# Two-branch cross-attention with split-precision matmuls and an output projection

A Trainium2 kernel in raw Bass, and a series of changes to it. Each change is traced through the code, then its result is given.

The kernel runs four stages in turn: `project` builds queries, keys and values, `tokens` handles a second attention over a few context tokens, `attend` runs the main attention for `G` = 16 heads, and `output` applies the output projection. On the main attention path operands are split into a high and a low part, and matmuls sum the three largest products. In `attend` the PE writes scores and value sums to PSUM, ScalarE takes the exponentials, VectorE and Pool form the low parts, and SP moves head data from DRAM scratch into rotating SBUF buffers. A score tile takes two matmul passes: the first uses `keys_a` and `queries_a`, and the second uses `keys_b` and `queries_b`, where row `SHIFT` pairs a one with the negated maximum. Every order between engines and DMAs comes from explicit semaphores such as `kb_ones`, `qkb_in`, `v_in`, `s_full` and `pv_done`.

## The inputs

The reference program's inputs, by name, type and shape:

~~~text
x: float32 [2, 1024, 640]
ctx_768: float32 [2, 2048, 384]
L0_xattn_Wq: float32 [640, 640]
L0_xattn_Wk: float32 [384, 640]
L0_xattn_Wv: float32 [384, 640]
L0_xattn_Wq_ca: float32 [4, 640]
L0_xattn_Wk_ca: float32 [384, 640]
L0_xattn_Wv_ca: float32 [384, 640]
L0_xattn_Wout: float32 [640, 640]
L0_xattn_b_out: float32 [640]
~~~

## The kernel

This version passes the check below. Parts that the changes do not touch are left out, as marked.

~~~python
from contextlib import ExitStack
from dataclasses import dataclass
from typing import Callable
import concourse.bass as bass
from concourse import mybir
import numpy as np
F32 = mybir.dt.float32
F32R = mybir.dt.float32r
ALU = mybir.AluOpType
ACT = mybir.ActivationFunctionType
AX = mybir.AxisListType.X
P = 128
B, SQ, HID = 2, 1024, 640
SKV, CD, NT = 2048, 384, 4
SK = SKV - NT
NH = 8
D = HID // NH
SCALE = float(D) ** -0.5
MC, KC = HID // P, CD // P
HT = NH * NT
K3 = 3 * HT
CH = 512
HALF = HID // 2
KT = SKV // P
LASTK = SK - (KT - 1) * P
ST = SQ // P
G = B * NH
DA = D + 1
LO_A = P - D
LO_B = D - LO_A
SHIFT = D + LO_B
RING = 5
MAX_FROM = 6
PB = 4
PF = 3
NA = 3
MXN = ST * SKV // CH
STEPS = MXN + 1
PHASE = 512
FIRST_PIECES = (2, 3, 2, 3, 3, 2, 3, 3, 2, 3, 3, 3)
EARLY = 4
POOL_T = (4, 9, 14)
SPLIT_AT = 1
SLOTS = (1, 0, 2, 3)
FOLD_AT = {0: (0, 1, 2), 1: (3, 4, 5), 2: (6, 7), 3: (8, 9)}
GROUPS_AT = {("q", 1): (0, 1, 2, 3, 4), ("k", 2): (0, 2, 4), ("v", 2): (1, 4, 7), ("k", 3): (1,)}
def gather_index():
    return np.linspace(0, CD - 1, SQ).astype(np.int64)
def token_row(h):
    return 32 * (h % 4) + 16 * (h // 4)
def quarter(h):
    return slice(32 * (h % 4), 32 * (h % 4 + 1))
def products(a, b):
    return ((a[0], b[0]), (a[0], b[1]), (a[1], b[0]))
# ... lines 55 to 61 left out
class Scope:
    def __init__(self, nc, stack, sems):
        self.nc, self.stack, self.sems = nc, stack, sems
    def sb(self, name, shape, dt=F32):
        return self.stack.enter_context(self.nc.sbuf_tensor(name, shape, dt))
    def place_before(self, name, shape, dt=F32):
        with self.nc.sbuf_tensor(name, shape, dt) as t:
            return t
    def place_row(self, *tensors):
        with ExitStack() as row:
            return [row.enter_context(self.nc.sbuf_tensor(*t)) for t in tensors]
    def align(self, name):
        free = -(-self.nc.sbuf_base // 32) * 32
        if free % PHASE:
            self.sb(name, [P, (PHASE - free % PHASE) // 4])
    def psum(self, name, shape, dt=F32):
        return self.stack.enter_context(self.nc.psum_tensor(name, shape, dt))
    def sem(self, name):
        return self.sems.enter_context(self.nc.semaphore(name))
class Heads:
    def __init__(self, s, spare, spare2, b1, eye, mrow):
        sb, sem = s.sb, s.sem
        self.a = [sb(f"a{r}", [P, SKV + SQ], F32R) for r in range(2)]
        self.b = [sb("b0", [P, SKV + SQ], F32R), b1]
        self.v_s = [self.value_pair(s, 0)]
        self.one = sb("one", [P, 1])
        self.mpart = sb("mpart", [P, 2, ST, SKV // CH])
        self.mtop = sb("mtop", [P, 2, ST])
        self.mneg = sb("mneg", [P, 2, ST], F32R)
        self.eye, self.mrow = eye, mrow
        self.qk_in = [sem(f"at_qk_in{r}") for r in range(NA)]
        self.qkb_in = [sem(f"at_qkb_in{p}") for p in range(2)]
        self.neg_in = [sem(f"at_neg_in{p}") for p in range(2)]
        self.v_in = [sem(f"at_v_in{p}") for p in range(2)]
        self.one_done, self.kb_ones = sem("at_one"), sem("at_kb_ones")
        self.mx_full, self.mx_done = sem("at_mx_full"), sem("at_mx_done")
        self.mtop_done, self.neg_done, self.eye_done = sem("at_mtop"), sem("at_neg"), sem("at_eye")
        self.o_raw = [spare2[0:DA, 0:SQ], spare[0:DA, 0:SQ]]
        self.den = [None, sb("den1", [P, ST])]
        self.rden = [None, sb("rden1", [P, ST])]
        self.rbc = spare[0:D, SQ:2 * SQ]
        self.o_act = sem("at_o_act")
        self.den_in = [sem(f"at_den_in{p}") for p in range(2)]
        self.rden_done = [sem(f"at_rden{p}") for p in range(2)]
        self.rden_out, self.rbc_in, self.norm_done = sem("at_rden_out"), sem("at_rbc_in"), sem("at_norm")
        self.hs_out = [sem(f"at_hs_out{p}") for p in range(2)]
        self.s_full, self.e_done, self.ph_done = sem("at_s_full"), sem("at_exp"), sem("at_ph")
        self.pv_done = sem("at_pv")
    @staticmethod
    def value_pair(s, p):
        return s.sb(f"v{p}", [P, 2, KT, DA], F32R)
    def second(self, s):
        s.align("small_pad")
        self.a.append(s.sb("a2", [P, SKV + SQ], F32R))
        self.v_s.append(self.value_pair(s, 1))
        self.den[0], self.rden[0] = s.sb("den0", [P, ST]), s.sb("rden0", [P, ST])
    def keys_a(self, g):
        return self.a[g % NA][:, 0:SKV]
    def queries_a(self, g):
        return self.a[g % NA][:, SKV:SKV + SQ]
    def keys_b(self, g):
        return self.b[g % 2][:, 0:SKV]
    def queries_b(self, g):
        return self.b[g % 2][:, SKV:SKV + SQ]
    def fill_ones(self, pool, p):
        pool.memset(self.keys_b(p)[3 * 32:SHIFT + 1, :].bitcast(F32), 1.0).then_inc(self.kb_ones, 1)
    def load_a(self, sp, scratch, g):
        r = lambda off, n: bass.ds(g * D + off, n)
        f = lambda x: x.bitcast(F32)
        qa, ka = self.queries_a(g), self.keys_a(g)
        for dst, src in (
            (f(qa[0:D, :]), scratch["qh"][r(0, D), :]),
            (f(qa[D:P, :]), scratch["qh"][r(0, LO_A), :]),
            (f(ka[0:D, :]), scratch["kh"][r(0, D), :]),
            (f(ka[D:P, :]), scratch["kl"][r(0, LO_A), :]),
        ):
            sp.dma_start(dst, src).then_inc(self.qk_in[g % NA], 16)
    def load_b(self, sp, scratch, g):
        r = lambda off, n: bass.ds(g * D + off, n)
        f = lambda x: x.bitcast(F32)
        qb, kb = self.queries_b(g), self.keys_b(g)
        for dst, src in (
            (f(qb[0:D, :]), scratch["ql"][r(0, D), :]),
            (f(qb[D:SHIFT, :]), scratch["qh"][r(LO_A, LO_B), :]),
            (f(kb[0:D, :]), scratch["kh"][r(0, D), :]),
            (f(kb[D:SHIFT, :]), scratch["kl"][r(LO_A, LO_B), :]),
        ):
            sp.dma_start(dst, src).then_inc(self.qkb_in[g % 2], 16)
    def load_v(self, sp, scratch, g):
        for i, src in enumerate((scratch["vh"], scratch["vl"])):
            sp.dma_start(self.v_s[g % 2][:, i].rearrange("p t d -> p (t d)").bitcast(F32), src[g, :, :]).then_inc(self.v_in[g % 2], 16)
    def a_loaded(self, pe, g):
        pe.wait_ge(self.qk_in[g % NA], (g // NA + 1) * 64)
    def shift(self, sp, g):
        p = g % 2
        sp.wait_ge(self.mx_done, (g + 1) * STEPS)
        sp.dma_start(self.queries_b(g)[SHIFT:SHIFT + 1, :].rearrange("o (t q) -> o t q", q=P).bitcast(F32),
                     self.mrow[:, p, :].bitcast(F32)).then_inc(self.neg_in[p], 16)
    def score_piece(self, pe, mx_ps, g, k):
# ... lines 161 to 194 left out
    def invert(self, dve, g):
        p = g % 2
        dve.wait_ge(self.den_in[p], (g // 2 + 1) * 16)
        dve.reciprocal(self.rden[p][:], self.den[p][:]).then_inc(self.rden_done[p], 1)
# ... lines 199 to 217 left out
    def put(self, eng, scratch, g):
        p = g % 2
        eng.wait_ge(self.norm_done, g + 1)
        eng.dma_start(scratch["hs"][g * D:(g + 1) * D, :], self.o_raw[p][0:D, :]).then_inc(self.hs_out[p], 16)
def project(nc, outer, kept, w, d, scratch):
    NS = SKV // CH
    NQ = SQ // CH
    with ExitStack() as stack:
# ... lines 226 to 274 left out
        NJ = len(jobs)
# ... lines 276 to 280 left out
        def read_ctx(c):
            return last["v", c] + 1 + NJ if c >= 0 else last["v", c + NS] + 1
        def read_x(c):
            return last["u", c] + 1 + NJ if c >= 0 else last["u", c + NQ] + 1
        NSP, NR = len(split_jobs), len(ring_jobs)
# ... lines 286 to 288 left out
        def gpsimd(pool):
            pool.sem_inc(ctx_lo, 3)
            pool.sem_inc(x_lo, 1)
            for b in range(B):
                for c in range(NS):
                    if b == 0 and c == 1:
                        pool.wait_ge(w_in[3], 16)
                    if b == 0 and c == 2:
                        pool.wait_ge(ctx0_lo, KC)
                    pool.wait_ge(ctx_lo, b * NS + c + 1)
                    if b or c:
                        pool.dma_start(ctx_f[c % 2][:], ctxT[:, b:b + 1, :, c * CH:(c + 1) * CH]
                                       ).then_inc(ctx_in[c % 2], 16)
                    if c < NQ and (b or c):
                        q = c
                        if b == 0:
                            pool.wait_ge(full, last["v", 0] + 1 + NJ)
                        pool.wait_ge(x_lo, b * NQ + q + 1)
                        pool.dma_start(x_f[:], xT[:, bass.ds(b, 1), :, q * CH:(q + 1) * CH]
                                       ).then_inc(x_in, 16)
                    if b == 0 and c == 0:
                        pool.wait_ge(wk_lo, KC)
                        pool.wait_ge(w_lo, 2)
                        pool.memset(v_t[:, 0, :, :, :, D:DA], 1.0).then_inc(v_ones, 1)
                        pool.wait_ge(v_ones, 1)
                        pool.memset(v_t[:, 1, :, :, :, D:DA], 0.0).then_inc(v_ones, 1)
                    if b == 0 and c == 1:
                        pool.wait_ge(w_lo, 3)
                        pool.dma_start(ca_raw[:].rearrange("p (b n) -> p b n", b=B),
                                       d["ca_rows"].rearrange("b k n -> k b n")).then_inc(ca_in, 16)
            pool.wait_ge(ca1_done, NH)
            pool.wait_ge(top_done, 2 * B)
            shift_tokens(pool, kept, ca1, B - 1)
        def sync(sp):
            for k in range(KC):
                sp.dma_start(stages[0][1][:, k, :], d["wk"][k * P:(k + 1) * P, :]).then_inc(wk_in[k], 16)
            for n, (name, stage) in list(enumerate(stages))[1:]:
                sp.dma_start(stage, d[name].rearrange("(m p) n -> p m n", p=P)).then_inc(w_in[n], 16)
                if name == "wqca":
                    sp.dma_start(marks[:], d["marks"]).then_inc(marks_in, 16)
                    sp.dma_start(x_f[:], xT[:, 0:1, :, 0:CH]).then_inc(x0_in, 16)
            for b in range(B):
                nr = ns = 0
                for n, (kind, c, m) in enumerate(jobs):
                    if (b, kind, c, m) == (B - 1, "k", NQ, 0):
                        sp.wait_ge(full, b * NJ + read_x(NQ - 1))
                        sp.wait_ge(x_lo, B * NQ + 1)
                        sp.dma_start(kept["wqT"][:], d["wqT"].rearrange("(m p) n -> p m n", p=P)
                                     ).then_inc(kept["wqT_in"], 16)
                        x1 = d["x_ones"].rearrange("b (t p) (h d) -> b p t h d", p=P, d=DA)[B - 1]
                        for t in range(ST):
                            sp.dma_start(kept["xn1"][:, t], x1[:, t]).then_inc(kept["xn1_in"][t // 2], 16)
                        for name in ("wkca", "caT", "mask", "wvca"):
                            sp.dma_start(kept[name], d[name].rearrange("(m p) n -> p m n", p=P)
                                         ).then_inc(kept["small_in"], 16)
                    if kind in "kq":
                        hi, lo = ring[nr % RING]
                        to = scratch["kh"], scratch["kl"]
                        if kind == "q":
                            to = scratch["qh"], scratch["ql"]
                        at = (bass.ds(b * HID + m * P, P), slice(c * CH, (c + 1) * CH))
                        sp.wait_ge(hi_done, b * NSP + ns + 1)
                        sp.dma_start(to[0][at], hi[:].bitcast(F32)).then_inc(ring_out[nr % RING], 16)
                        sp.wait_ge(done, b * NJ + n + 1 + 8)
                        sp.dma_start(to[1][at], lo[:].bitcast(F32)).then_inc(ring_out[nr % RING], 16)
                        nr += 1
                    if kind in "kquv":
                        ns += 1
                    if kind == "v" and m[0] == CH // P - 1:
                        u = m[1]
                        if (b, c, u) == (0, 0, 0):
                            sp.wait_ge(v_ones, 2)
                        sp.wait_ge(done, b * NJ + n + 1 + 8)
                        some, at = bass.ds(b * NH + u * NH // 2, NH // 2), c * CH // P * DA
                        for i, to in enumerate((scratch["vh"], scratch["vl"])):
                            sp.dma_start(to[some, :, at:at + CH // P * DA].rearrange("h p n -> p h n"),
                                         v_t[:, i, u].rearrange("p h t d -> p h (t d)")
                                         ).then_inc(v_out[u], 16)
# ... lines 367 to 371 left out
            def split_ctx(b, c):
                act.wait_ge(ctx_in[c % 2], (b * (NS // 2) + c // 2 + c % 2) * 16)
                act.wait_ge(full, b * NJ + read_ctx(c - 2))
                act.activation(ctx_s[c % 2][0][:], ctx_f[c % 2][:, 0], ACT.Copy).then_inc(ctx_hi, 1)
# ... lines 376 to 382 left out
            def split_ca():
                act.wait_ge(ca_in, 16)
                act.activation(ca[:], ca_raw[:], ACT.Identity, scale=marks[:, 3:4]).then_inc(ca_hi, 1)
            def spread_ca(h):
                if h == 0:
                    act.wait_ge(ca_lo, 1)
                spread_tokens(act, kept, ca1, B - 1, h).then_inc(ca1_done, 1)
# ... lines 390 to 394 left out
            def split_w(n):
                name, stage = stages[n]
                act.wait_ge(w_in[n], 16)
                act.activation(w[name][0][:], stage, ACT.Copy).then_inc(w_hi, 1)
# ... lines 399 to 443 left out
        def vector(dve):
            def split_ctx(b, c):
                dve.wait_ge(ctx_hi, b * NS + c)
                hi, lo = ctx_s[c % 2]
                dve.tensor_tensor(lo[:], ctx_f[c % 2][:, 0], hi[:].bitcast(F32), ALU.subtract).then_inc(ctx_lo, 1)
            def split_x(b, q):
                dve.wait_ge(x_hi, b * NQ + q + 1)
                hi, lo = x_s
                dve.tensor_tensor(lo[:], x_f[:, 0], hi[:].bitcast(F32), ALU.subtract).then_inc(x_lo, 1)
            def split_ca():
                dve.wait_ge(ca_hi, 1)
                dve.scalar_tensor_tensor(out=ca[:], in0=ca_raw[:], scalar=marks[:, 4:5],
                                         in1=ca[:].bitcast(F32), op0=ALU.mult, op1=ALU.add).then_inc(ca_lo, 1)
# ... lines 457 to 471 left out
            def split_w(n):
                name, stage = stages[n]
                dve.wait_ge(w_hi, n)
                dve.tensor_tensor(w[name][1][:], stage, w[name][0][:].bitcast(F32),
                                  ALU.subtract).then_inc(w_lo, 1)
# ... lines 477 to 479 left out
            for b in range(B):
                nr = ns = 0
                for n, (kind, c, m) in enumerate(jobs):
# ... lines 483 to 516 left out
                    else:
                        hi, lo = ring[nr % RING]
                        dve.tensor_tensor(lo[:], bank[:], hi[:].bitcast(F32), ALU.subtract).then_inc(done, 1)
                        nr += 1
                    ns += 1
        def tensor(pe):
            def first_keys():
                for k in range(KC):
                    for i, (a, y) in enumerate(products(w["wk"], ctx_s[0])):
# ... lines 526 to 532 left out
                        for m in range(MC):
                            mm = pe.matmul(banks[m][:], a[:, k, m * P:(m + 1) * P], y[:, k, :],
                                           start=k == 0 and i == 0, stop=k == KC - 1 and i == 2)
                            if k == KC - 1 and i == 2:
                                mm.then_inc(full, 1)
            pe.sem_inc(done, 8)
            pe.sem_inc(full, NJ)
            for b in range(B):
                for n, (kind, c, m) in enumerate(jobs):
# ... lines 542 to 565 left out
                    for k in range(nk):
# ... lines 567 to 581 left out
                        for i, (a, y) in enumerate(pairs):
                            mm = pe.matmul(to, a, y, start=k == 0 and i == 0, stop=k == nk - 1 and i == 2)
                    mm.then_inc(full, 1)
        def written(eng):
            eng.wait_ge(full, (B + 1) * NJ)
            for i in range(RING):
                eng.wait_ge(ring_out[i], 32 + B * NR // RING * 32)
            for i in range(2):
                eng.wait_ge(v_out[i], B * NS * 32)
        def evicted(pe, left):
            pe.wait_ge(done, B * NJ + 8 - left)
        return Stage(sync, gpsimd, scalar, vector, tensor), written, evicted
def spread_tokens(act, kept, to, b, h):
    at = (b * 2 + h // 4) * CD
    return act.activation(to[:, h * CD:(h + 1) * CD], kept["ca"][:, at:at + CD].bitcast(F32), ACT.Copy,
                          scale=kept["marks"][:, 5 + h % 4:6 + h % 4])
# ... lines 598 to 603 left out
def tokens(nc, outer, kept, at, written, evicted, d, scratch):
    with ExitStack() as stack:
# ... lines 606 to 646 left out
        for c in range(KC):
            q = np.flatnonzero(idx // P == c)
            lo, hi = int(q[0]), int(q[-1]) + 1
            cuts = [lo, CH, hi] if lo < CH < hi else [lo, hi]
            spans += [(c, a, z) for a, z in zip(cuts, cuts[1:])]
        order = (1, 0)
        heads = [(b, h) for b in order for h in range(NH)]
        rows = lambda a: a.rearrange("(m p) n -> p m n", p=P)
        def maxima(k):
            k -= MAX_FROM * pairs
            return [k] if 0 <= k < STEPS else []
        def folded(n):
            return 4 * (n + 1) + (n >= NH) + 5 * (n > NH)
        def sync(sp):
            xv = d["x_ones"].rearrange("b (t p) (h d) -> b p t h d", p=P, d=DA)
            def values(b):
                for t in range(ST):
                    sp.dma_start(xn[b][:, t], xv[b, :, t]).then_inc(xn_in[b][t // 2], 16)
            written(sp)
            sp.dma_start(kept["wk2"][:], d["wk2_frame"]).then_inc(wk2_in, 16)
            sp.dma_start(eye_f[:], d["eye"]).then_inc(eye_in, 16)
            sp.wait_ge(wk2_full, 1)
            sp.dma_start(wout[:], rows(d["wout"])).then_inc(wout_in, 16)
            at.load_a(sp, scratch, 0)
            values(0)
            sp.wait_ge(kept["ca_lo"], 1)
            sp.dma_start(onehot_f, d["onehot"]).then_inc(oh_in, 16)
            sp.wait_ge(at.kb_ones, 1)
            at.load_b(sp, scratch, 0)
            at.load_v(sp, scratch, 0)
            at.load_a(sp, scratch, 1)
            sp.wait_ge(ca0_done, NH)
            shift_tokens(sp, kept, ca[0], 0)
            at.shift(sp, 0)
        def gpsimd(pool):
            written(pool)
            at.fill_ones(pool, 0)
            pool.wait_ge(at.kb_ones, 1)
            pool.memset(at.one[:], 1.0).then_inc(at.one_done, 1)
            pool.wait_ge(at.one_done, 1)
            pool.wait_ge(eye_in, 16)
            pool.tensor_tensor(at.eye[:], eye_f[:], at.one[:].to_broadcast([P, P]), ALU.mult).then_inc(at.eye_done, 1)
            pool.wait_ge(oh_in, 16)
            pool.tensor_tensor(onehot[:], onehot_f, at.one[:].to_broadcast([P, SQ]), ALU.mult).then_inc(oh_done, 1)
        def scalar(act):
            def raw_out(n):
                act.wait_ge(pv_done, (n + 1) * pairs)
                if n >= 2:
                    act.wait_ge(t_full, n - 1)
                act.activation(raw[n % 2][:], acc_ps[n % 2], ACT.Copy).then_inc(raw_done, 1)
            def exp2(i):
                b = order[i]
                act.wait_ge(d2_done, i + 1)
                act.activation(s2[:, b], s2[:, b], ACT.Exp, scale=SCALE).then_inc(e2_done, 1)
            def vw_out(k):
                b, u = divmod(k, 2)
                act.wait_ge(vw_full, k + 1)
                act.activation(kept["vw"][:, b, u * HALF:(u + 1) * HALF], f_ps[u][0:K3, 0:HALF],
                               ACT.Copy).then_inc(vw_hi, 1)
            def copy_gathered(i):
                b = order[i]
                act.wait_ge(g_full, i + 1)
                act.activation(kept["p2g"][:, b, :], s_ps[b][0:K3].rearrange("p u n -> p (u n)"),
                               ACT.Copy).then_inc(g_done, 1)
            for n, (b, h) in enumerate(heads):
                for j in range(pairs):
                    k = n * pairs + j
# ... lines 714 to 734 left out
            def chained(ins):
                steps[0] += 1
                ins.then_inc(step, 1)
                dve.wait_ge(step, steps[0])
# ... lines 739 to 749 left out
            def center(b):
                v = s2[:, b].rearrange("p c (h t) -> p (c h) t", t=NT)
                chained(dve.tensor_reduce(t2[:, b, :], v, AX, ALU.max))
                dve.tensor_tensor(v, v, t2[:, b, :, None].to_broadcast([P, KC * NH, NT]),
                                  ALU.subtract).then_inc(d2_done, 1)
# ... lines 755 to 808 left out
        def tensor(pe):
            def fold_tokens(group):
# ... lines 811 to 817 left out
                if m == MC - 1:
                    mm.then_inc(tok_full, 1)
            def fold_keys():
                pe.wait_ge(wqT_in, 16)
                pe.wait_ge(bd_done, 4 * B)
                for h in range(NH):
                    for m in range(MC):
                        mm = pe.matmul(f_ps[0][0:D, h * B * HT:(h + 1) * B * HT], wqT[:, m, h * D:(h + 1) * D],
                                       bd[0][:, m].rearrange("p b h t -> p (b h t)"),
                                       start=m == 0, stop=m == MC - 1)
                mm.then_inc(wk2_full, 1)
            def fold_values(b, u):
                pe.wait_ge(wout_in, 16)
                if b:
                    pe.wait_ge(vw_done, u + 1)
                for m in range(MC):
                    own = bd[1][:, m, b].rearrange("p r h t -> p (r h t)")
                    mm = pe.matmul(f_ps[u][0:K3, 0:HALF], own,
                                   wout[:, m, u * HALF:(u + 1) * HALF], start=m == 0, stop=m == MC - 1)
                mm.then_inc(vw_full, 1)
            def gather(i):
                b = order[i]
                pe.wait_ge(p2_done, i + 1)
                pe.wait_ge(e_done, total - 1 + (b == (total - 1) % 2))
                for c, a, z in spans:
                    mm = pe.matmul(s_ps[b][0:K3, a // CH, a % CH:a % CH + z - a],
                                   p2[:, b, c].rearrange("p r h t -> p (r h t)"),
                                   onehot[:, a:z], start=True, stop=True)
                mm.then_inc(g_full, 1)
            def scores(k):
                n, j = divmod(k, pairs)
                b, h = heads[n]
                if j == 0:
                    pe.wait_ge(ntop_in[b][h], 16)
                if k < 2:
                    evicted(pe, 4 - 2 * k)
                else:
                    pe.wait_ge(e_done, k - 1)
                for t in range(2):
                    st = 2 * j + t
                    mm = pe.matmul(s_ps[k % 2][:, t, 0:CD],
                                   kept["u"][:, b * SQ + st * P:b * SQ + (st + 1) * P],
                                   ca[b][:, h * CD:(h + 1) * CD], start=True, stop=True)
                mm.then_inc(s_full, 1)
            def token_scores(n):
                b, h = heads[n]
# ... lines 864 to 866 left out
                for c in range(KC):
                    mm = pe.matmul(t_ps[n % 2][:, c, :], raw[n % 2][:, c * P:(c + 1) * P],
                                   kept["wk2"][:, b, h, :], start=True, stop=True)
                mm.then_inc(t_full, 1)
            total = len(heads) * pairs
            scores(0)
            for k in range(total):
# ... lines 874 to 885 left out
                for t in range(2):
                    mm = pe.matmul(acc_ps[n % 2], xn[b][:, 2 * j + t, h, :], p1[k % 3][:, t, :],
                                   start=j == 0 and t == 0, stop=j == pairs - 1 and t == 1)
                mm.then_inc(pv_done, 1)
                for m in maxima(k):
                    if m == 0:
# ... lines 892 to 908 left out
        def folded_values(pe):
            pe.wait_ge(vw_done, 2 * B)
        def gathered(eng, n):
            eng.wait_ge(g_done, n)
        return Stage(sync, gpsimd, scalar, vector, tensor), folded_values, gathered
def pieces(n):
    if n < KT - EARLY:
        return [(1, k) for k in range(sum(FIRST_PIECES[:n]), sum(FIRST_PIECES[:n + 1]))]
    g, t = divmod(n + EARLY, KT)
    each = MXN // KT
    rows = [None, (g, MXN)] if t == 0 and g < G else []
    return rows + ([(g + 1, each * t + k) for k in range(each)] if g + 1 < G else [])
def attend(nc, outer, kept, at, wout, folded_values, gathered, d, scratch):
    assert sum(FIRST_PIECES) == MXN and len(FIRST_PIECES) == KT - EARLY
    with ExitStack() as stack:
        s = Scope(nc, stack, outer.sems)
        at.second(s)
        v_s, o_raw = at.v_s, at.o_raw
        wout_f = kept["ca_f"][:].rearrange("p (m n) -> p m n", m=MC)
        prob = kept["probs"]
        s.align("v1_pad")
        prob_hi = s.sb("prob_hi", [P, PB, SQ], F32R)
        prob_lo = s.sb("prob_lo", [P, PB, SQ], F32R)
        at.prob_hi = prob_hi
        ph, pl = [prob_hi[:, i] for i in range(PB)], [prob_lo[:, i] for i in range(PB)]
        wide = [s.psum(f"at_ps{i}", [P, 2, CH]) for i in range(4)]
        s_ps = [wide[i][:].rearrange("p u n -> p (u n)") for i in (0, 2)]
        mx_ps = [wide[1][:, i] for i in range(2)]
        o_ps = wide[3][0:DA].rearrange("p u n -> p (u n)")
        at.wide = wide
        s_full, e_done, ph_done, pv_done = at.s_full, at.e_done, at.ph_done, at.pv_done
        pl_dve, pl_pool = s.sem("at_pl_dve"), s.sem("at_pl_pool")
        wout_in, wout_hi, wout_lo = s.sem("at_wout_in"), s.sem("at_wout_hi"), s.sem("at_wout_lo")
        N = G * KT
        keys = lambda n: P if n % KT < KT - 1 else LASTK
        on_pool = [n % KT in POOL_T and n < N - KT for n in range(N)]
        def wait_low(eng, n):
            if on_pool[n]:
                eng.wait_ge(pl_pool, on_pool[:n + 1].count(True))
            else:
                eng.wait_ge(pl_dve, on_pool[:n + 1].count(False))
        def make_low(eng, n, sem):
            r = keys(n)
            eng.wait_ge(e_done, n + 1)
            eng.tensor_tensor(pl[n % PB][0:r, :], prob[n % PF][0:r, :], ph[n % PB][0:r, :].bitcast(F32),
                              ALU.subtract).then_inc(sem, 1)
        def sync(sp, prefetch):
            gathered(sp, B)
            sp.wait_ge(at.kb_ones, 2)
            at.load_b(sp, scratch, 1)
            at.load_a(sp, scratch, 2)
            at.load_v(sp, scratch, 1)
            sp.dma_start(wout_f, d["wout"].rearrange("(m p) n -> p m n", p=P)).then_inc(wout_in, 16)
            at.shift(sp, 1)
            for g in range(1, G):
                sp.wait_ge(s_full, g * KT)
                if g + 2 < G:
                    at.load_a(sp, scratch, g + 2)
                else:
                    prefetch(sp, g + 2 - G)
                if g + 1 < G:
                    at.load_b(sp, scratch, g + 1)
                at.spread(sp, scratch, g - 1)
                if g + 1 < G:
                    sp.wait_ge(pv_done, g * KT)
                    at.load_v(sp, scratch, g + 1)
                at.put(sp, scratch, g - 1)
                if g + 1 < G:
                    at.shift(sp, g + 1)
        def gpsimd(pool):
            def split_wout(k):
                m, low = divmod(k, 2)
                hi, lo = wout
                if low:
                    pool.wait_ge(wout_hi, m + 1)
                    pool.tensor_tensor(lo[:, m, :], wout_f[:, m, :], hi[:, m, :].bitcast(F32),
                                       ALU.subtract).then_inc(wout_lo, 1)
                else:
                    pool.wait_ge(wout_in, 16)
                    pool.tensor_tensor(hi[:, m, :], wout_f[:, m, :], at.one[:].to_broadcast([P, HID]),
                                       ALU.mult).then_inc(wout_hi, 1)
            gathered(pool, B)
            at.fill_ones(pool, 1)
            pool.wait_ge(at.kb_ones, 2)
            for n in range(N):
                g, t = divmod(n, KT)
                if n + 1 < N and on_pool[n + 1]:
                    make_low(pool, n + 1, pl_pool)
                if t == 6 and 1 <= g <= 2 * MC:
                    split_wout(g - 1)
                if t == 11 and g:
                    at.normalise(pool, g - 1)
            pool.wait_ge(wout_lo, MC)
        def scalar(act):
            def exp(n, between=lambda: None):
                r = keys(n)
                act.wait_ge(s_full, n + 1)
                if n >= PB:
                    act.wait_ge(pv_done, n + 1 - PB)
                act.activation(ph[n % PB][0:r, :], s_ps[n % 2][0:r, :], ACT.Exp, scale=SCALE
                               ).then_inc(ph_done, 1)
                between()
                if n >= PF:
                    wait_low(act, n - PF)
                act.activation(prob[n % PF][0:r, :], s_ps[n % 2][0:r, :], ACT.Exp, scale=SCALE
                               ).then_inc(e_done, 1)
            def take(g):
                act.wait_ge(pv_done, (g + 1) * KT)
                if g >= 2:
                    act.wait_ge(at.hs_out[g % 2], 16 * (g // 2))
                act.activation(o_raw[g % 2][:], o_ps, ACT.Copy).then_inc(at.o_act, 1)
            exp(0)
            exp(1)
            for n in range(N):
                g, t = divmod(n, KT)
                between = (lambda: take(g)) if t == KT - 1 else (lambda: None)
                if n + 2 < N:
# ... lines 1026 to 1028 left out
        def vector(dve, early_split):
            def split(n):
                if n < N and not on_pool[n]:
                    make_low(dve, n, pl_dve)
            split(0)
            for n in range(N):
                g, t = divmod(n, KT)
                todo = [piece for piece in pieces(n) if piece]
                first = SPLIT_AT if todo and todo[0][1] < MXN else 0
                for h, k in todo[:first]:
                    at.max_piece(dve, mx_ps, h, k)
                split(n + 1)
                for h, k in todo[first:]:
                    at.max_piece(dve, mx_ps, h, k)
                if todo and todo[-1][1] == MXN - 1:
                    at.top(dve, todo[-1][0])
                if t == 3 and g:
                    at.invert(dve, g - 1)
                if g == G - 1:
                    early_split(dve, t)
        def tensor(pe):
            def scores(n, between):
                g, t = divmod(n, KT)
                r = keys(n)
                if t == 0:
                    at.a_loaded(pe, g)
                    pe.wait_ge(at.qkb_in[g % 2], (g // 2 + 1) * 64)
                    pe.wait_ge(at.neg_in[g % 2], (g // 2 + 1) * 16)
                if n >= 2:
                    pe.wait_ge(e_done, n - 1)
                for a, y, first in ((at.keys_a(g), at.queries_a(g), True), (at.keys_b(g), at.queries_b(g), False)):
                    rows = P if first else SHIFT + 1
                    for u in range(2):
                        mm = pe.matmul(s_ps[n % 2][0:r, u * CH:(u + 1) * CH], a[0:rows, t * P:t * P + r],
                                       y[0:rows, u * CH:(u + 1) * CH], start=first, stop=not first)
                    if first:
                        between()
                mm.then_inc(s_full, 1)
            def values(n, between):
                g, t = divmod(n, KT)
                r = keys(n)
                if t == 0:
                    pe.wait_ge(at.v_in[g % 2], (g // 2 + 1) * 32)
                    if g:
                        pe.wait_ge(at.o_act, g)
                pe.wait_ge(ph_done, n + 1)
                hi, lo = v_s[g % 2][:, 0], v_s[g % 2][:, 1]
                for m, (a, y) in enumerate(((hi, ph), (lo, ph), (hi, pl))):
                    if y is pl:
                        wait_low(pe, n)
                    for u in range(2):
                        mm = pe.matmul(o_ps[:, u * CH:(u + 1) * CH], a[0:r, t, :],
                                       y[n % PB][0:r, u * CH:(u + 1) * CH],
                                       start=t == 0 and m == 0, stop=t == KT - 1 and m == 2)
                    if m < 2:
                        between()
                mm.then_inc(pv_done, 1)
            pe.wait_ge(at.kb_ones, 1)
            folded_values(pe)
            scores(0, lambda: None)
            gathered(pe, 1)
            scores(1, lambda: None)
            gathered(pe, B)
            for n in range(N):
                todo = pieces(n)
                def between():
                    piece = todo.pop(0) if todo else None
                    if piece:
                        at.score_piece(pe, mx_ps, *piece)
                if n == 0:
                    between()
                    between()
                if n + 2 < N:
                    scores(n + 2, between)
                values(n, between)
                while todo:
                    between()
        return Stage(sync, gpsimd, scalar, vector, tensor)
def output(nc, outer, kept, at, wout, d, scratch, out):
    with ExitStack() as stack:
        s = Scope(nc, stack, outer.sems)
        bias = kept["u_flat"][:, 0:HID]
        x_t = [kept["u_flat"][:, (1 + i) * HID:(2 + i) * HID] for i in range(2)]
        o_t = [a[:, 0:HID] for a in kept["probs"]]
        NO, NU, TU, NT_OUT = len(o_t), B * SQ // CH, CH // P, B * ST
        unit = lambda a: a[:, 0:MC * CH].rearrange("p (m n) -> p m n", m=MC)
        values = lambda p: at.v_s[p][:].rearrange("p i t d -> p (i t d)")
        whole = [unit(a) for a in (at.a[1], at.b[0], at.a[0], values(1))]
        high = [unit(a) for a in (at.a[2], values(0), at.b[1], at.prob_hi[:].rearrange("p i n -> p (i n)"))]
        hs_v = scratch["hs"].rearrange("(b m p) q -> b p m q", m=MC, p=P)
        halves = SQ // CH
        N, LAST = G * KT, NT_OUT - 1
        bias_in = s.sem("o_bias_in")
        hs_in = [s.sem(f"o_hs_in{i}") for i in range(NU)]
        x_in = [s.sem(f"o_x_in{p}") for p in range(2)]
        hi, lo = [s.sem(f"o_hi{i}") for i in range(NU)], [s.sem(f"o_lo{i}") for i in range(NU)]
        xb, full, done = s.sem("o_xb"), s.sem("o_full"), s.sem("o_done")
        o_out = [s.sem(f"o_out{i}") for i in range(NO)]
        def load_unit(sp, i):
            b, q = divmod(i, halves)
            sp.dma_start(whole[i].bitcast(F32), hs_v[b, :, :, q * CH:(q + 1) * CH]).then_inc(hs_in[i], 16)
        def load_x(eng, n):
            b, t = divmod(n, ST)
            eng.dma_start(x_t[n % 2], d["x"][b, t * P:(t + 1) * P, :]).then_inc(x_in[n % 2], 16)
# ... lines 1133 to 1141 left out
        def high_part(dve, i, m):
            if m == 0:
                dve.wait_ge(hs_in[i], 16)
            dve.tensor_copy(high[i][:, m], whole[i][:, m].bitcast(F32)).then_inc(hi[i], 1)
        def low_part(dve, i, m):
            dve.wait_ge(hi[i], m + 1)
            dve.tensor_tensor(whole[i][:, m], whole[i][:, m].bitcast(F32), high[i][:, m].bitcast(F32),
                              ALU.subtract).then_inc(lo[i], 1)
        def early_split(dve, t):
            first = KT - 2 * MC
            if t == first:
                dve.wait_ge(at.s_full, (G - 1) * KT)
            if t == first + MC:
                dve.wait_ge(at.pv_done, (G - 1) * KT)
            if t >= first:
                i, m = divmod(t - first, MC)
                high_part(dve, i, m)
                low_part(dve, i, m)
        def sync(sp):
            at.spread(sp, scratch, G - 1)
            at.put(sp, scratch, G - 1)
            for p in range(2):
                sp.wait_ge(at.hs_out[p], 16 * G // 2)
            sp.wait_ge(at.s_full, N)
            load_unit(sp, 2)
            sp.wait_ge(at.pv_done, N)
            load_unit(sp, 3)
        def gpsimd(pool):
            def add_bias(n):
                pool.wait_ge(x_in[n % 2], (n // 2 + 1) * 16)
                pool.tensor_tensor(x_t[n % 2], x_t[n % 2], bias, ALU.add).then_inc(xb, 1)
            pool.wait_ge(bias_in, 16)
            pool.wait_ge(lo[1], MC)
            for n in range(2):
                add_bias(n)
            at.normalise(pool, G - 1)
            for n in range(2, NT_OUT):
                add_bias(n)
        def scalar(act):
            for n in range(NT_OUT):
                act.wait_ge(done, n + 1)
                rows, cols = slice(n * P, (n + 1) * P), slice(0, HALF if n == LAST else HID)
                act.dma_start(out[rows, cols], o_t[n % NO][:, cols]).then_inc(o_out[n % NO], 16)
                if n + 2 < NT_OUT:
                    load_x(act, n + 2)
                i = {TU: 2, TU + 2: 3}.get(n)
                if i:
                    act.wait_ge(hs_in[i], 16)
                    if i == NU - 1:
                        act.wait_ge(at.pv_done, N)
                    act.activation(high[i], whole[i].bitcast(F32), ACT.Copy).then_inc(hi[i], MC)
            act.wait_ge(done, NT_OUT + 1)
            act.dma_start(out[LAST * P:(LAST + 1) * P, HALF:HID], o_t[LAST % NO][:, HALF:HID]
# ... lines 1195 to 1218 left out
        def tensor(pe):
            for n in range(NT_OUT):
# ... lines 1221 to 1231 left out
                if t == 0:
                    pe.wait_ge(lo[i], MC)
                    pe.wait_ge(hi[i], MC)
                tokens_of = slice(t * P, (t + 1) * P)
                for us in ((0, 1),) if n < LAST else ((0,), (1,)):
# ... lines 1237 to 1241 left out
                    for u in us:
                        mm = pe.matmul(ps[:, u, 0:HALF], kept["p2g"][:, b, q * P:(q + 1) * P],
                                       kept["vw"][:, b, u * HALF:(u + 1) * HALF], start=False, stop=True)
                    mm.then_inc(full, 1)
        return Stage(sync, gpsimd, scalar, vector, tensor), prefetch, early_split
def program(nc, d, out):
    dram = lambda name, shape: nc.dram_tensor(name, shape, F32, kind="Internal").ap()
# ... lines 1249 to 1319 left out
            def _(sp):
                projecting.sync(sp)
                asking.sync(sp)
                attending.sync(sp, prefetch)
                ending.sync(sp)
            @block.gpsimd
            def _(pool):
                projecting.gpsimd(pool)
                asking.gpsimd(pool)
                attending.gpsimd(pool)
                ending.gpsimd(pool)
            @block.scalar
            def _(act):
                projecting.scalar(act)
                asking.scalar(act)
                attending.scalar(act)
                ending.scalar(act)
# ... lines 1337 to 1379 left out
def kernel(x, ctx_768, L0_xattn_Wq, L0_xattn_Wk, L0_xattn_Wv, L0_xattn_Wq_ca, L0_xattn_Wk_ca,
# ... lines 1381 to 1387 left out
    for name, v in layouts(*a).items():
        arrays[f"in_{name}"] = np.ascontiguousarray(v)
        d[name] = nc.dram_tensor(f"in_{name}", v.shape, mybir.dt.from_np(v.dtype), kind="ExternalInput").ap()
    out = nc.dram_tensor("out", (B, SQ, HID), F32, kind="ExternalOutput").ap()
# ... lines 1392 to 1395 left out
~~~

## The check

Each version is built for the chip and then run in the instruction-level simulator with its race detector on. The run must end, and the outputs must be finite and agree with the reference within bounds. A version can fail by a data race (a PSUM bank conflict among them), a semaphore race, a deadlock, NaN or inf, wrong values, a read of memory that it has not written, or a refusal by the build. The simulator fills memory that was never written with NaN and refuses most reads of bytes that still belong to an earlier tile.

## Change 1, to the kernel above

~~~diff
--- before.py
+++ after.py
@@ -83,7 +83,8 @@
         sb, sem = s.sb, s.sem
         self.a = [sb(f"a{r}", [P, SKV + SQ], F32R) for r in range(2)]
         self.b = [sb("b0", [P, SKV + SQ], F32R), b1]
-        self.v_s = [self.value_pair(s, 0)]
+        self.v_flat, self.v_s = [], []
+        self.value_pair(s, 0)
         self.one = sb("one", [P, 1])
         self.mpart = sb("mpart", [P, 2, ST, SKV // CH])
         self.mtop = sb("mtop", [P, 2, ST])
@@ -107,13 +108,14 @@
         self.hs_out = [sem(f"at_hs_out{p}") for p in range(2)]
         self.s_full, self.e_done, self.ph_done = sem("at_s_full"), sem("at_exp"), sem("at_ph")
         self.pv_done = sem("at_pv")
-    @staticmethod
-    def value_pair(s, p):
-        return s.sb(f"v{p}", [P, 2, KT, DA], F32R)
+    def value_pair(self, s, p):
+        n = 2 * KT * DA
+        self.v_flat.append(s.sb(f"v{p}", [P, n + P - DA], F32R))
+        self.v_s.append(self.v_flat[p][:, 0:n].rearrange("p (i t d) -> p i t d", i=2, t=KT))
     def second(self, s):
         s.align("small_pad")
         self.a.append(s.sb("a2", [P, SKV + SQ], F32R))
-        self.v_s.append(self.value_pair(s, 1))
+        self.value_pair(s, 1)
         self.den[0], self.rden[0] = s.sb("den0", [P, ST]), s.sb("rden0", [P, ST])
     def keys_a(self, g):
         return self.a[g % NA][:, 0:SKV]
@@ -124,7 +126,11 @@
     def queries_b(self, g):
         return self.b[g % 2][:, SKV:SKV + SQ]
     def fill_ones(self, pool, p):
-        pool.memset(self.keys_b(p)[3 * 32:SHIFT + 1, :].bitcast(F32), 1.0).then_inc(self.kb_ones, 1)
+        pool.memset(self.keys_b(p)[3 * 32:P, :].bitcast(F32), 1.0).then_inc(self.kb_ones, 1)
+        pool.wait_ge(self.kb_ones, 3 * p + 1)
+        pool.memset(self.queries_b(p)[3 * 32:P, :].bitcast(F32), 0.0).then_inc(self.kb_ones, 1)
+        pool.wait_ge(self.kb_ones, 3 * p + 2)
+        pool.memset(self.v_flat[p][:, 2 * KT * DA:].bitcast(F32), 0.0).then_inc(self.kb_ones, 1)
     def load_a(self, sp, scratch, g):
         r = lambda off, n: bass.ds(g * D + off, n)
         f = lambda x: x.bitcast(F32)
@@ -671,7 +677,7 @@
             values(0)
             sp.wait_ge(kept["ca_lo"], 1)
             sp.dma_start(onehot_f, d["onehot"]).then_inc(oh_in, 16)
-            sp.wait_ge(at.kb_ones, 1)
+            sp.wait_ge(at.kb_ones, 3)
             at.load_b(sp, scratch, 0)
             at.load_v(sp, scratch, 0)
             at.load_a(sp, scratch, 1)
@@ -681,7 +687,7 @@
         def gpsimd(pool):
             written(pool)
             at.fill_ones(pool, 0)
-            pool.wait_ge(at.kb_ones, 1)
+            pool.wait_ge(at.kb_ones, 3)
             pool.memset(at.one[:], 1.0).then_inc(at.one_done, 1)
             pool.wait_ge(at.one_done, 1)
             pool.wait_ge(eye_in, 16)
@@ -954,7 +960,7 @@
                               ALU.subtract).then_inc(sem, 1)
         def sync(sp, prefetch):
             gathered(sp, B)
-            sp.wait_ge(at.kb_ones, 2)
+            sp.wait_ge(at.kb_ones, 6)
             at.load_b(sp, scratch, 1)
             at.load_a(sp, scratch, 2)
             at.load_v(sp, scratch, 1)
@@ -989,7 +995,7 @@
                                        ALU.mult).then_inc(wout_hi, 1)
             gathered(pool, B)
             at.fill_ones(pool, 1)
-            pool.wait_ge(at.kb_ones, 2)
+            pool.wait_ge(at.kb_ones, 6)
             for n in range(N):
                 g, t = divmod(n, KT)
                 if n + 1 < N and on_pool[n + 1]:
@@ -1057,10 +1063,9 @@
                 if n >= 2:
                     pe.wait_ge(e_done, n - 1)
                 for a, y, first in ((at.keys_a(g), at.queries_a(g), True), (at.keys_b(g), at.queries_b(g), False)):
-                    rows = P if first else SHIFT + 1
                     for u in range(2):
-                        mm = pe.matmul(s_ps[n % 2][0:r, u * CH:(u + 1) * CH], a[0:rows, t * P:t * P + r],
-                                       y[0:rows, u * CH:(u + 1) * CH], start=first, stop=not first)
+                        mm = pe.matmul(s_ps[n % 2][0:r, u * CH:(u + 1) * CH], a[:, t * P:t * P + r],
+                                       y[:, u * CH:(u + 1) * CH], start=first, stop=not first)
                     if first:
                         between()
                 mm.then_inc(s_full, 1)
@@ -1072,18 +1077,18 @@
                     if g:
                         pe.wait_ge(at.o_act, g)
                 pe.wait_ge(ph_done, n + 1)
-                hi, lo = v_s[g % 2][:, 0], v_s[g % 2][:, 1]
-                for m, (a, y) in enumerate(((hi, ph), (lo, ph), (hi, pl))):
+                at_hi, at_lo = t * DA, (KT + t) * DA
+                for m, (a, y) in enumerate(((at_hi, ph), (at_lo, ph), (at_hi, pl))):
                     if y is pl:
                         wait_low(pe, n)
                     for u in range(2):
-                        mm = pe.matmul(o_ps[:, u * CH:(u + 1) * CH], a[0:r, t, :],
+                        mm = pe.matmul(wide[3][:, u], at.v_flat[g % 2][0:r, a:a + P],
                                        y[n % PB][0:r, u * CH:(u + 1) * CH],
                                        start=t == 0 and m == 0, stop=t == KT - 1 and m == 2)
                     if m < 2:
                         between()
                 mm.then_inc(pv_done, 1)
-            pe.wait_ge(at.kb_ones, 1)
+            pe.wait_ge(at.kb_ones, 3)
             folded_values(pe)
             scores(0, lambda: None)
             gathered(pe, 1)
@@ -1112,7 +1117,7 @@
         o_t = [a[:, 0:HID] for a in kept["probs"]]
         NO, NU, TU, NT_OUT = len(o_t), B * SQ // CH, CH // P, B * ST
         unit = lambda a: a[:, 0:MC * CH].rearrange("p (m n) -> p m n", m=MC)
-        values = lambda p: at.v_s[p][:].rearrange("p i t d -> p (i t d)")
+        values = lambda p: at.v_flat[p]
         whole = [unit(a) for a in (at.a[1], at.b[0], at.a[0], values(1))]
         high = [unit(a) for a in (at.a[2], values(0), at.b[1], at.prob_hi[:].rearrange("p i n -> p (i n)"))]
         hs_v = scratch["hs"].rearrange("(b m p) q -> b p m q", m=MC, p=P)
~~~

The change widens the second score pass to all 128 rows and the value matmuls to 128 columns, adds padding to the value buffers, and makes `fill_ones` three memsets counted on `kb_ones`. Two things are to be checked: whether rows above `SHIFT` in `keys_b` and `queries_b` add exactly zero to the scores, and whether every 128-column window of `v_flat` stays inside written, allocated memory.

`D` is 80, so `SHIFT` is 112. `fill_ones` sets rows 96 to 127 of `keys_b(p)` to 1.0 and the same rows of `queries_b(p)` to 0.0. `load_b` then writes rows 0 to 111 of both, and `shift` writes row 112 of the queries. `sync` issues these DMAs only after 3 on `kb_ones` for buffer 0 and 6 for buffer 1, which is every increment of one and of two `fill_ones` calls. Loads for later heads end at row 111 too. Rows 113 to 127 therefore keep 1.0 against 0.0, and each product is exactly zero.

`v_flat` has 2 × 16 × 81 + 47 = 2639 columns. The last window starts at (16 + 15) × 81 = 2511 and ends at 2639. Columns below 2592 come from the two DMAs of `load_v`, which the PE awaits with 32 per load on `v_in`. The other 47 come from the third memset, finished before `sync` issues those DMAs. The extra outputs fill rows 81 to 127 of `wide[3]`, while `take` copies `o_ps`, rows 0 to 80.

Verdict: it passes the check.

Result: the version passed the check.

## Change 2, on top of change 1

~~~diff
--- before.py
+++ after.py
@@ -929,7 +929,7 @@
     with ExitStack() as stack:
         s = Scope(nc, stack, outer.sems)
         at.second(s)
-        v_s, o_raw = at.v_s, at.o_raw
+        o_raw = at.o_raw
         wout_f = kept["ca_f"][:].rearrange("p (m n) -> p m n", m=MC)
         prob = kept["probs"]
         s.align("v1_pad")
@@ -1088,7 +1088,7 @@
                     if m < 2:
                         between()
                 mm.then_inc(pv_done, 1)
-            pe.wait_ge(at.kb_ones, 3)
+            pe.wait_ge(at.kb_ones, 1)
             folded_values(pe)
             scores(0, lambda: None)
             gathered(pe, 1)
@@ -1117,7 +1117,7 @@
         o_t = [a[:, 0:HID] for a in kept["probs"]]
         NO, NU, TU, NT_OUT = len(o_t), B * SQ // CH, CH // P, B * ST
         unit = lambda a: a[:, 0:MC * CH].rearrange("p (m n) -> p m n", m=MC)
-        values = lambda p: at.v_flat[p]
+        values = lambda p: at.v_s[p][:].rearrange("p i t d -> p (i t d)")
         whole = [unit(a) for a in (at.a[1], at.b[0], at.a[0], values(1))]
         high = [unit(a) for a in (at.a[2], values(0), at.b[1], at.prob_hi[:].rearrange("p i n -> p (i n)"))]
         hs_v = scratch["hs"].rearrange("(b m p) q -> b p m q", m=MC, p=P)
~~~

The change lowers the PE's opening wait on `kb_ones` from 3 to 1, builds `values` in `output` from `at.v_s`, and drops an unused local. Two things are to be checked: whether the PE's reads of `queries_b(0)` and the `v_flat[0]` tail are ordered after their memsets through `qkb_in` and `v_in`, and whether flattening `at.v_s[p]` yields the same elements as `v_flat`.

`fill_ones(pool, 0)` raises `kb_ones` three times, so the PE's wait for 1 covers the keys memset only. In `tokens`, `sync` keeps `sp.wait_ge(at.kb_ones, 3)` ahead of `load_b` and `load_v`. At `t == 0`, `scores(0, ...)` waits for 64 on `qkb_in[0]`, which is four DMAs of 16, all issued after that wait. The value matmuls wait for 32 on `v_in[0]`, which is two DMAs issued after the same wait. Reaching either count means all three memsets had finished. For buffer 1 `sync` waits for 6 before its loads, so `qkb_in[1]` and `v_in[1]` carry the same order.

`v_s[p]` is `self.v_flat[p][:, 0:n]` split by `"p (i t d) -> p i t d"`, with n = 2592. Element (i, t, d) sits at column 1296i + 81t + d. The new `values` merges the axes in the same order and gives back columns 0 to 2591. `unit` takes the first `MC * CH` = 2560 of them, the same elements as from `v_flat`. The dropped local is not needed by `values` in `attend`, which reads `at.v_flat`.

Verdict: it passes the check.

Result: the version passed the check.

## Change 3, on top of change 1

~~~diff
--- before.py
+++ after.py
@@ -677,7 +677,7 @@
             values(0)
             sp.wait_ge(kept["ca_lo"], 1)
             sp.dma_start(onehot_f, d["onehot"]).then_inc(oh_in, 16)
-            sp.wait_ge(at.kb_ones, 3)
+            sp.wait_ge(at.kb_ones, 1)
             at.load_b(sp, scratch, 0)
             at.load_v(sp, scratch, 0)
             at.load_a(sp, scratch, 1)
@@ -687,7 +687,7 @@
         def gpsimd(pool):
             written(pool)
             at.fill_ones(pool, 0)
-            pool.wait_ge(at.kb_ones, 3)
+            pool.wait_ge(at.kb_ones, 1)
             pool.memset(at.one[:], 1.0).then_inc(at.one_done, 1)
             pool.wait_ge(at.one_done, 1)
             pool.wait_ge(eye_in, 16)
@@ -929,7 +929,7 @@
     with ExitStack() as stack:
         s = Scope(nc, stack, outer.sems)
         at.second(s)
-        v_s, o_raw = at.v_s, at.o_raw
+        o_raw = at.o_raw
         wout_f = kept["ca_f"][:].rearrange("p (m n) -> p m n", m=MC)
         prob = kept["probs"]
         s.align("v1_pad")
~~~

The change lowers the `kb_ones` waits of `sync` and `gpsimd` in `tokens` from 3 to 1 and drops an unused local. Two things are to be checked: whether `load_b`'s writes to `queries_b(0)` are ordered after the zero memset of rows 96 to 127, and whether the Pool work from the `at.one` memset on needs only the first memset of `fill_ones` finished.

The first memset of `fill_ones(pool, 0)` brings `kb_ones` to 1. That value releases `pool.wait_ge(self.kb_ones, 3 * p + 1)`, so Pool starts the zero memset over rows 96 to 127 of `queries_b(0)`. The same value now releases SP, which goes on to `load_b`. Its second DMA fills `f(qb[D:SHIFT, :])`, rows 80 to 111, from `scratch["qh"]`. Both write rows 96 to 111 of the query half of `b0`. SP's other waits before it, `written(sp)`, `wk2_full` and `ca_lo`, count other work and not this memset. The two writes are unordered, and a memset that lands second would wipe 16 rows of high query parts.

On Pool, `fill_ones` has itself waited for 2 before its third memset, so only the `v_flat[0]` tail is still open when `at.one` is filled. `at.one` is a separate buffer, and both memsets span all 128 partitions from partition 0. The next `tensor_tensor` waits for `at.one_done` and `eye_in`. That place holds with the wait at 1; the race on `b0` remains.

Verdict: it fails with a data race.

Result: the version failed with a data race.

~~~text
RaceCondition: Single-core race (core 0)
WRITE(b0) without proper synchronization with prior op WRITE(b0) which is Pool instruction #27, but this WRITE is only synchronized with Pool instructions through #26. The current op is SDMA packets on HWDGE queue of SP (qSPDynamicHW) engines 0,1,2,3,4,5,6,7,8,9,10,11,12,13,14,15 (#190 on engine 0).
Prior Instruction I-831 :  PL Memset wait:S[at_kb_ones]>=1 out=[dt.float32@b0_set+296960:[[3072, 32], [1, 1024]]] mode=Const constant=0  update:S[at_kb_ones]++1
Current Instruction I-392 :  SP DMACopy out=[dt.float32@b0_set+247808:[[3072, 32], [1, 1024]]] in=[dt.float32@q_hi_d_set+49152:[[1024, 32], [1, 1024]]] queue=qSPDynamicHW mode=Copy oob_is_err=True cce_op=AluOpType.bypass single_packet=False ant_dge_precooked=True  update:S[at_qkb_in0]+=16
Prior Instruction Traceback:
  File
~~~

## Change 4, on top of change 1

~~~diff
--- before.py
+++ after.py
@@ -929,7 +929,7 @@
     with ExitStack() as stack:
         s = Scope(nc, stack, outer.sems)
         at.second(s)
-        v_s, o_raw = at.v_s, at.o_raw
+        o_raw = at.o_raw
         wout_f = kept["ca_f"][:].rearrange("p (m n) -> p m n", m=MC)
         prob = kept["probs"]
         s.align("v1_pad")
@@ -960,7 +960,7 @@
                               ALU.subtract).then_inc(sem, 1)
         def sync(sp, prefetch):
             gathered(sp, B)
-            sp.wait_ge(at.kb_ones, 6)
+            sp.wait_ge(at.kb_ones, 2)
             at.load_b(sp, scratch, 1)
             at.load_a(sp, scratch, 2)
             at.load_v(sp, scratch, 1)
@@ -995,7 +995,7 @@
                                        ALU.mult).then_inc(wout_hi, 1)
             gathered(pool, B)
             at.fill_ones(pool, 1)
-            pool.wait_ge(at.kb_ones, 6)
+            pool.wait_ge(at.kb_ones, 2)
             for n in range(N):
                 g, t = divmod(n, KT)
                 if n + 1 < N and on_pool[n + 1]:
~~~

The change lowers the `kb_ones` waits of `sync` and `gpsimd` in `attend` from 6 to 2 and drops an unused local. Two things are to be checked: whether `load_b` for head 1 starts only after the memsets of `keys_b(1)` and `queries_b(1)` finish, and whether the PE's reads of the `v_flat[1]` tail are ordered after its memset.

SP has already passed `sp.wait_ge(at.kb_ones, 3)` in `tokens`, so a wait for 2 in `attend` is true on arrival. What remains is `gathered(sp, B)`, and Pool starts `at.fill_ones(pool, 1)` after the same condition, `gathered(pool, B)`. Pool's first memset writes 1.0 to rows 96 to 127 of `keys_b(1)`. At the same time SP issues `load_b(sp, scratch, 1)`, whose last DMA writes `f(kb[D:SHIFT, :])`, rows 80 to 111, with low key parts. Rows 96 to 111 of `b1` have two unordered writers. The query half has the same fault against the zero memset, but that memset first waits for `kb_ones` 4, so the keys memset is met first.

The `v_flat[1]` tail is first read at `t` = 15 of head 1, n = 31, by the window that starts at 2511. Before that, `wait_low(pe, 4)` awaits a 128-row `make_low` queued on Pool behind the tail memset. By the Trainium skill ("GPSIMD Engine Reference"), a core starts an instruction after its share of the one before, so this order stands. The race on `b1` remains.

Verdict: it fails with a data race.

Result: the version failed with a data race.

~~~text
RaceCondition: Single-core race (core 0)
WRITE(b1) without proper synchronization with prior op WRITE(b1) which is Pool instruction #33, but this WRITE is only synchronized with Pool instructions through #32. The current op is SDMA packets on HWDGE queue of SP (qSPDynamicHW) engines 0,1,2,3,4,5,6,7,8,9,10,11,12,13,14,15 (#211 on engine 0).
Prior Instruction I-842 :  PL Memset wait:S[tk_g_done]>=2 out=[dt.float32@b1_set+294912:[[3072, 32], [1, 2048]]] mode=Const constant=1065353216  update:S[at_kb_ones]++1
Current Instruction I-417 :  SP DMACopy out=[dt.float32@b1_set+245760:[[3072, 32], [1, 2048]]] in=[dt.float32@k_lo_d_set+262144:[[2048, 32], [1, 2048]]] queue=qSPDynamicHW mode=Copy oob_is_err=True cce_op=AluOpType.bypass single_packet=False ant_dge_precooked=True  update:S[at_qkb_in1]+=16
~~~

## Change 5, on top of change 1

This one passes the check and is taken as given; a later change starts from it.

~~~diff
--- before.py
+++ after.py
@@ -929,7 +929,7 @@
     with ExitStack() as stack:
         s = Scope(nc, stack, outer.sems)
         at.second(s)
-        v_s, o_raw = at.v_s, at.o_raw
+        o_raw = at.o_raw
         wout_f = kept["ca_f"][:].rearrange("p (m n) -> p m n", m=MC)
         prob = kept["probs"]
         s.align("v1_pad")
~~~

## Change 6, to the kernel above

~~~diff
--- before.py
+++ after.py
@@ -1057,10 +1057,9 @@
                 if n >= 2:
                     pe.wait_ge(e_done, n - 1)
                 for a, y, first in ((at.keys_a(g), at.queries_a(g), True), (at.keys_b(g), at.queries_b(g), False)):
-                    rows = P if first else SHIFT + 1
                     for u in range(2):
-                        mm = pe.matmul(s_ps[n % 2][0:r, u * CH:(u + 1) * CH], a[0:rows, t * P:t * P + r],
-                                       y[0:rows, u * CH:(u + 1) * CH], start=first, stop=not first)
+                        mm = pe.matmul(s_ps[n % 2][0:r, u * CH:(u + 1) * CH], a[:, t * P:t * P + r],
+                                       y[:, u * CH:(u + 1) * CH], start=first, stop=not first)
                     if first:
                         between()
                 mm.then_inc(s_full, 1)
~~~

The change makes the second score pass contract over all 128 rows of `keys_b` and `queries_b` instead of the first `SHIFT + 1`, leaving `fill_ones` as it was. Two things are to be checked: whether rows 113 to 127 of both buffers are written before the PE reads them, and whether the products of those rows add exactly zero to `s_ps`.

Here `fill_ones` is one memset over `self.keys_b(p)[3 * 32:SHIFT + 1, :]`, and `SHIFT` is 112, so it covers rows 96 to 112. The destinations of `load_b` end with `qb[D:SHIFT, :]` and `kb[D:SHIFT, :]`, row 111. `shift` writes `[SHIFT:SHIFT + 1, :]`, row 112 of the queries. Before its first second pass the PE waits for 1 on `kb_ones`, 64 on `qkb_in[0]` and 16 on `neg_in[0]`, and all the writes behind these counts stop at row 112. The operands `a[:, t * P:t * P + r]` and `y[:, u * CH:(u + 1) * CH]` now reach row 127. That adds 15 rows of `b0` which these writes leave alone. The first write to `b0` stands behind `written(pool)`, which lets the DMAs out of `project`'s `v_t` finish, a sign that an earlier stage used this space. The check refuses such a read.

A zero product would need a zero in one operand and a finite number in the other. `fill_ones` puts neither in rows 113 to 127, so a chip would add leftover products to every score.

Verdict: it reads memory that it has not written, or goes out of bounds.

Result: the version read memory that it had not written, or went out of bounds.

~~~text
RuntimeError: Attempt to read data for sbuf tensor b0 (id: 61) accessed memory that's potentially conflicting with
  - v_t (line 66, 
~~~

## Change 7, on top of change 5

~~~diff
--- before.py
+++ after.py
@@ -1063,9 +1063,10 @@
                 if n >= 2:
                     pe.wait_ge(e_done, n - 1)
                 for a, y, first in ((at.keys_a(g), at.queries_a(g), True), (at.keys_b(g), at.queries_b(g), False)):
+                    rows = P if first else SHIFT + 1
                     for u in range(2):
-                        mm = pe.matmul(s_ps[n % 2][0:r, u * CH:(u + 1) * CH], a[:, t * P:t * P + r],
-                                       y[:, u * CH:(u + 1) * CH], start=first, stop=not first)
+                        mm = pe.matmul(s_ps[n % 2][0:r, u * CH:(u + 1) * CH], a[0:rows, t * P:t * P + r],
+                                       y[0:rows, u * CH:(u + 1) * CH], start=first, stop=not first)
                     if first:
                         between()
                 mm.then_inc(s_full, 1)
~~~

The change limits the second score pass to the first `SHIFT + 1` rows again, keeping the three memsets of `fill_ones` and the 128-column value matmuls. Two things are to be checked: whether rows 0 to `SHIFT` of `keys_b` and `queries_b` hold every term that `s_ps` needs, and whether the `v_flat` windows still read only written memory, ordered after its memset.

With `D` = 80, `LO_A` = 48 and `SHIFT` = 112, the first pass sums `kh`·`qh` over rows 0 to 79 and `kl`·`qh` for the first 48 components over rows 80 to 127. In the second pass rows 0 to 79 hold `kh` against `ql`, rows 80 to 111 hold the other 32 components of `kl` against `qh`, and row 112 holds 1.0 against the value that `shift` writes. These are all three products and the shift. Rows 113 to 127 hold 1.0 against 0.0, so leaving them out changes no sum. Row 112 of the keys stays 1.0, since `load_b` stops at row 111.

The value windows reach column (16 + 15) × 81 + 128 = 2639, the width of `v_flat`. `load_v` writes columns 0 to 2591, and the third memset writes the last 47. `sync` waits for 3 on `kb_ones` before `load_v` for buffer 0 and for 6 before buffer 1, and the PE then waits for both DMAs on `v_in`. Each window thus reads finished writes.

Verdict: it passes the check.

Result: the version passed the check.
